# A change to a kernel

A Trainium2 kernel in Tile for eight cores. Each change is traced through the code before it is run; then its result is given, and at the end why.

## The kernel

This version passes the check below.

~~~python
import math
import ml_dtypes
import numpy as np
import concourse.bass as bass
from concourse import mybir
BF = mybir.dt.bfloat16
F32 = mybir.dt.float32
I32 = mybir.dt.int32
I16 = mybir.dt.int16
ALU = mybir.AluOpType
ACTF = mybir.ActivationFunctionType
AX = mybir.AxisListType
ALLC = ("core_a", "core_b", "hbm")
SHIFTROW = -56.0
BIG = 1024.0
NPAIR = 9
def input_shard_spec():
    return {
        "L0_attn_x": ("core_a", None, None),
        "L0_ffn_w_gating": (None, None, ALLC),
        "L0_ffn_w_linear": (ALLC, None),
        "L1_ffn_w_gate_up": (ALLC, None),
        "L1_ffn_w_proj": (None, ALLC),
        "L1_attn_wq": (ALLC, None),
        "L1_attn_wk": (ALLC, None),
        "L1_attn_wv": (ALLC, None),
        "L1_attn_wo": (ALLC, None),
    }
def _pair_block(j, i):
    return j - i if i <= j else i - j - 1
def _tables():
    inv = 1.0 / (10000.0 ** (np.arange(0, 8, 2, dtype=np.float32) / np.float32(8)))
    pos = np.arange(1024, dtype=np.float32)
    fr = np.outer(pos, inv.astype(np.float32)).astype(np.float32)
    cos = np.repeat(np.cos(fr), 2, axis=-1).astype(np.float32)
    sin = np.repeat(np.sin(fr), 2, axis=-1).astype(np.float32)
    sin[:, 0::2] *= -1.0
    tab = np.zeros((4, 128, NPAIR, 18), np.float32)
    for j in range(4):
        for i in range(NPAIR):
            b = _pair_block(j, i)
            tab[j, :, i, 0:8] = cos[b * 128:(b + 1) * 128]
            tab[j, :, i, 8:16] = sin[b * 128:(b + 1) * 128]
            tab[j, :, i, 16] = 1.0 if i <= j else 0.0
            tab[j, :, i, 17] = 0.0 if i <= j else 1.0
    return tab
def kernel(tc, ins, outs):
    nc = tc.nc
    out = outs[0]
    tab_d = nc.inline_tensor(_tables(), name="c_tab")
    k_idx = np.arange(128)
    cst = np.zeros((128, 256), np.float32)
    cst[:, 0:128] = np.eye(128)
    cst[:, 128:256] = (k_idx[:, None] <= k_idx[None, :]).astype(np.float32)
    cst_d = nc.inline_tensor(cst.astype(ml_dtypes.bfloat16), name="c_cst")
    slot = np.arange(128) % 8
    onehot = (slot[None, :] == np.arange(8)[:, None]).astype(np.float32)
    msk = np.zeros((128, 640), np.float32)
    for j in range(4):
        msk[32 * j:32 * j + 8, 0:128] = onehot
        msk[32 * j:32 * j + 8, 128:640] = np.tile(-BIG * (1.0 - onehot), (1, 4))
    msk_d = nc.inline_tensor(msk.astype(ml_dtypes.bfloat16), name="c_msk")
    wo_scr = nc.dram_tensor("wo_scr", [256, 256], BF)
    qkv_scr = [nc.dram_tensor("qkv_scr%d" % w, [256, 256], BF) for w in range(3)]
    pid_s = nc.sync.partition_id() % 4
    pid_a = nc.scalar.partition_id() % 4
    pid_g = nc.gpsimd.partition_id() % 4
    pid_v = nc.vector.partition_id() % 4
    def ind(pj, i):
        return (pj * (-1) + (i + 7)) >> 3
    def block(pj, i):
        if i == 0:
            return pj
        if i >= 4:
            return pj * (-1) + (i - 1)
        t = ind(pj, i)
        return (pj + (-i)) + t * (pj * (-2) + (2 * i - 1))
    from contextlib import ExitStack
    with ExitStack() as es:
        sb = es.enter_context(tc.tile_pool(name="sb", bufs=1))
        wk_pool = es.enter_context(tc.tile_pool(name="wk", bufs=2))
        pP = es.enter_context(tc.tile_pool(name="pP", bufs=10))
        ps = es.enter_context(tc.tile_pool(name="ps", bufs=1, space=bass.MemoryType.PSUM))
        ET = mybir.EngineType
        es.enter_context(tc.manual_schedule(engines={ET.PE, ET.Activation, ET.DVE, ET.Pool}))
        def st_tile(shape, dt=F32, name="st"):
            return ps.tile(shape, dt, tag="st", bufs=3, name=name)
        def mm_tile(shape, dt=F32, name="mm"):
            return ps.tile(shape, dt, tag="mm", bufs=1, name=name)
        V = nc.vector
        S = nc.scalar
        G = nc.gpsimd
        PE = nc.tensor
        xs = sb.tile([128, NPAIR, 256], BF, name="xs")
        xin = ins["L0_attn_x"]
        def load_x(eng, pj, i):
            b = block(pj, i)
            if not isinstance(b, int):
                b = b.with_bounds(min_val=0, max_val=7)
            eng.dma_start(out=xs[:, i, :], in_=xin[0, bass.ds(b * 128, 128), :])
        tab = sb.tile([128, NPAIR, 18], F32, name="tab")
        cstt = sb.tile([128, 256], BF, name="cstt")
        wkv = sb.tile([128, 2, 128], BF, name="wkv")
        wq = sb.tile([128, 2, 256], BF, name="wq")
        brow = sb.tile([128, 640], BF, name="brow")
        wo = sb.tile([128, 2, 256], BF, name="wo")
        raw0 = sb.tile([128, 768], BF, name="raw0")
        raw1 = sb.tile([128, 768], BF, name="raw1")
        raw2 = sb.tile([128, 256], BF, name="raw2")
        epst = sb.tile([128, 1], F32, name="epst")
        V.memset(epst[:], 1e-5)
        dum = sb.tile([128, 4], F32, name="dum")
        S.activation(dum[:, 0:1], epst[:], ACTF.Sqrt)
        mhalf = sb.tile([128, 4], F32, name="mhalf")
        kpad = sb.tile([128, NPAIR, 8, 32], BF, name="kpad")
        S.memzero(kpad[:, 1:8].rearrange("p a b d -> p (a b d)"))
        V.memset(brow[:], 0.0)
        WQE = nc.gpsimd
        WQE.dma_start(out=cstt[:], in_=cst_d[:, :])
        WQE.dma_start(out=wkv[:, :, 0:64], in_=ins["L0_attn_Wk"].rearrange("(c p) n -> p c n", p=128))
        WQE.dma_start(out=wkv[:, :, 64:128], in_=ins["L0_attn_Wv"].rearrange("(c p) n -> p c n", p=128))
        WQE.dma_start(out=wq[:], in_=ins["L0_attn_Wq"].rearrange("(c p) n -> p c n", p=128))
        bias = lambda nm, o, n: nc.sync.dma_start(out=brow[0:1, o:o + n], in_=ins[nm][:].unsqueeze(0))
        load_x(nc.sync, pid_s, 0)
        load_x(nc.scalar, pid_a, 8)
        nc.gpsimd.dma_start(out=tab[:], in_=tab_d[bass.ds(pid_g, 1), :, :, :].rearrange("a p t c -> (a p) t c"))
        load_x(nc.scalar, pid_a, 5)
        load_x(nc.sync, pid_s, 4)
        bias("L0_attn_bk", 0, 64)
        bias("L0_attn_bv", 64, 64)
        bias("L0_attn_bq", 128, 256)
        load_x(nc.sync, pid_s, 6)
        load_x(nc.sync, pid_s, 7)
        load_x(nc.gpsimd, pid_g, 1)
        load_x(nc.gpsimd, pid_g, 2)
        load_x(nc.sync, pid_s, 3)
        r0 = raw0[:, 0:512].rearrange("p (g c n) -> p g c n", g=2, c=2)
        for g in range(2):
            G.dma_start(out=r0[:, g], in_=ins["L0_ffn_w_gating"][g].rearrange("(c p) n -> p c n", p=128))
        G.dma_start(out=raw0[:, 512:768], in_=ins["L0_ffn_w_linear"][:, :])
        nc.sync.dma_start(out=raw1[:, 0:512].rearrange("p (c n) -> p c n", c=2), in_=ins["L1_ffn_w_gate_up"].rearrange("(c p) n -> p c n", p=128))
        nc.sync.dma_start(out=raw1[:, 512:768].rearrange("p (c n) -> p c n", c=2), in_=ins["L1_ffn_w_proj"].rearrange("(c p) n -> p c n", p=128))
        for w, nm in enumerate(("L1_attn_wq", "L1_attn_wk", "L1_attn_wv", "L1_attn_wo")):
            nc.sync.dma_start(out=raw2[32 * w:32 * w + 32, :], in_=ins[nm][:, :])
        nc.sync.dma_start(out=wo[:], in_=ins["L0_attn_Wo"].rearrange("(c p) n -> p c n", p=128))
        nc.sync.dma_start(out=brow[0:1, 384:640], in_=ins["L0_attn_bo"][:].unsqueeze(0))
        mskt = sb.tile([128, 640], BF, name="mskt")
        nc.sync.dma_start(out=mskt[:], in_=msk_d[:, :])
        ident = cstt[:, 0:128]
        tri = cstt[:, 128:256]
        ones = sb.tile([128, 128], BF, name="ones")
        V.memset(ones[:], 0.0)
        V.memset(ones[0:1, :], 1.0)
        zrow = sb.tile([1, 512], BF, name="zrow")
        V.memset(zrow[:], 0.0)
        onec = sb.tile([128, 1], BF, name="onec")
        V.memset(onec[:], 1.0)
        qpad = sb.tile([128, 2, 8, 4, 32], BF, name="qpad")
        V.memset(kpad[:, 0::8], 0.0)
        G.memset(mhalf[:], -0.5)
        V.memset(qpad[:].rearrange("p a b c d -> p (a b c d)"), 0.0)
        V.memset(qpad[:, :, :, :, 8], SHIFTROW)
        V.memset(kpad[:, 0::8, :, 8], 1.0)
        V.memset(kpad[:, 1:8, :, 8], 1.0)
        mv = sb.tile([128, NPAIR, 2], F32, name="mv")
        rstd = sb.tile([128, NPAIR], F32, name="rstd")
        nmr = sb.tile([128, NPAIR], F32, name="nmr")
        xn = sb.tile([128, NPAIR, 256], BF, name="xn")
        xnT = sb.tile([128, NPAIR, 2, 128], BF, name="xnT")
        qT = sb.tile([128, 2, 2, 4, 128], BF, name="qT")
        kT = sb.tile([128, NPAIR, 2, 128], BF, name="kT")
        vab = sb.tile([128, NPAIR, 8, 18], BF, name="vab")
        qsel = sb.tile([128, 3, 2, 4, 128], BF, name="qsel")
        mA = tab[:, :, 16:17]
        mB = tab[:, :, 17:18]
        def stats(t):
            st6 = wk_pool.tile([128, 6], F32, tag="st6", bufs=4, name="st6")
            V.bn_stats(st6[:], xs[:, t, :])
            V.bn_aggr(mv[:, t, :], st6[:])
        def pool_rsqrt(dst, var, n, add):
            a = wk_pool.tile([128, n], F32, tag="nwa", name="nwa")
            G.tensor_scalar(out=a[:], in0=var, scalar1=1.0, scalar2=add, op0=ALU.mult, op1=ALU.add)
            G.tensor_tensor(out=dst, in0=a[:], in1=mhalf[:, 0:n], op=ALU.pow)
        def xnorm(eng, t, dst=None):
            eng.tensor_scalar(out=xn[:, t, :] if dst is None else dst, in0=xs[:, t, :], scalar1=mv[:, t, 0:1], scalar2=rstd[:, t:t + 1], op0=ALU.subtract, op1=ALU.mult)
        def swap_rope(src, tabs, dst, shape, tagp):
            t1 = wk_pool.tile([128] + shape, F32, tag=tagp + "1", name="t1")
            t2 = wk_pool.tile([128] + shape, F32, tag=tagp + "2", name="t2")
            V.tensor_tensor(out=t1[:], in0=src, in1=tabs(0, 8, 1), op=ALU.mult)
            ix = (slice(None),) * len(shape)
            for e in range(2):
                V.tensor_tensor(out=t2[ix + (slice(e, None, 2),)], in0=src[ix + (slice(1 - e, None, 2),)], in1=tabs(8 + e, 16, 2), op=ALU.mult)
            V.tensor_tensor(out=dst, in0=t1[:], in1=t2[:], op=ALU.add)
        def kv_mm(pk, a, t):
            for kc in range(2):
                PE.matmul(pk[:, a, 0:128], lhsT=xnT[:, t, kc, :], rhs=wkv[:, kc, :], start=(kc == 0), stop=False)
            PE.matmul(pk[:, a, 0:128], lhsT=ones[:], rhs=brow[:, 0:128], start=False, stop=True)
        def sl(t0, T, step):
            return slice(t0, t0 + (T - 1) * step + 1, step)
        def k_side(pk, t0, T, step):
            ts = sl(t0, T, step)
            kv = pk[:, 0:T, 0:64].rearrange("p t (h d) -> p t h d", d=8)
            swap_rope(kv, lambda a, b, st: tab[:, ts, a:b:st].unsqueeze(2).to_broadcast([128, T, 8, (b - a + st - 1) // st]), kpad[:, ts, :, 0:8], [T, 8, 8], "rk%d" % T)
        def v_side(pk, t0, T, step, halves):
            ts = sl(t0, T, step)
            vv = pk[:, 0:T, 64:128].rearrange("p t (h d) -> p t h d", d=8)
            if "A" in halves:
                V.tensor_tensor(out=vab[:, ts, :, 0:8], in0=vv, in1=mA[:, ts].unsqueeze(2).to_broadcast([128, T, 8, 8]), op=ALU.mult)
            if "B" in halves:
                V.tensor_tensor(out=vab[:, ts, :, 9:17], in0=vv, in1=mB[:, ts].unsqueeze(2).to_broadcast([128, T, 8, 8]), op=ALU.mult)
        def k_tr(ptk, a, t):
            for s in range(2):
                PE.transpose(ptk[:, a, s, :], kpad[:, t, 4 * s:4 * s + 4, :].rearrange("p j d -> p (j d)"), ident)
        def e4m3(src, dst, n, minexp, tagp, bufs=2):
            e = wk_pool.tile([128, n], BF, tag=tagp + "e", bufs=bufs, name="e")
            V.tensor_scalar(out=e[:].bitcast(I16), in0=src.bitcast(I16), scalar1=0x7F80, scalar2=None, op0=ALU.bitwise_and)
            V.tensor_scalar(out=e[:], in0=e[:], scalar1=float(2.0 ** minexp), scalar2=1.5 * 2.0 ** 4, op0=ALU.max, op1=ALU.mult)
            t = wk_pool.tile([128, n], BF, tag=tagp + "t", bufs=bufs, name="t")
            V.tensor_tensor(out=t[:], in0=src, in1=e[:], op=ALU.add)
            V.tensor_tensor(out=dst, in0=t[:], in1=e[:], op=ALU.subtract)
        pay0 = sb.tile([128, 768], BF, name="pay0")
        pay1 = sb.tile([128, 1024], BF, name="pay1")
        gat0 = sb.tile([128, 8, 768], BF, name="gat0")
        gat1 = sb.tile([128, 8, 1024], BF, name="gat1")
        def weights0_a():
            e = sb.tile([128, 768], BF, name="w8e")
            V.tensor_scalar(out=e[:].bitcast(I16), in0=raw0[:].bitcast(I16), scalar1=0x7F80, scalar2=None, op0=ALU.bitwise_and)
            V.tensor_scalar(out=e[:], in0=e[:], scalar1=float(2.0 ** -6), scalar2=1.5 * 2.0 ** 4, op0=ALU.max, op1=ALU.mult)
            w0[0] = e
        def weights0_b():
            e = w0[0]
            t = sb.tile([128, 768], BF, name="w8t")
            G.tensor_tensor(out=t[:], in0=raw0[:], in1=e[:], op=ALU.add)
            G.tensor_tensor(out=pay0[:], in0=t[:], in1=e[:], op=ALU.subtract)
            G.tensor_scalar(out=pay0[:, 512:768], in0=pay0[:, 512:768], scalar1=0.5, scalar2=1.0, op0=ALU.mult, op1=ALU.mult)
        own = (0, 8)
        for t in own:
            stats(t)
            S.activation(rstd[:, t:t + 1], mv[:, t, 1:2], ACTF.Sqrt, bias=epst[:])
        pt2 = mm_tile([128, 2, 2, 128], BF, name="pt2")
        for a, t in enumerate(own):
            V.reciprocal(rstd[:, t:t + 1], rstd[:, t:t + 1])
            xnorm(V, t)
            for c in range(2):
                PE.transpose(pt2[:, a, c, :], xn[:, t, c * 128:(c + 1) * 128], ident)
        V.tensor_copy(out=xnT[:, 0], in_=pt2[:, 0])
        S.copy(out=xnT[:, 8], in_=pt2[:, 1])
        S.activation(dum[:, 1:2], epst[:], ACTF.Exp)
        stats(4)
        stats(5)
        wqp = wq[:].rearrange("p c (s j g d) -> p c s g j d", s=2, j=4, g=4)
        bqp = brow[:, 128:384].rearrange("p (s j g d) -> p s g j d", s=2, j=4, g=4)
        pa = st_tile([128, 2, 512], F32, name="pa")
        def q_mm(c):
            for s in range(2):
                o = pa[:, c, 128 * s:128 * s + 128].rearrange("p (g j d) -> p g j d", g=4, j=4)
                for kc in range(2):
                    PE.matmul(o, lhsT=xnT[:, own[c], kc, :], rhs=wqp[:, kc, s], start=(kc == 0), stop=False)
                PE.matmul(o, lhsT=ones[:], rhs=bqp[:, s], start=False, stop=True)
        def kv_own(c):
            for kc in range(2):
                PE.matmul(pa[:, c, 256:384], lhsT=xnT[:, own[c], kc, :], rhs=wkv[:, kc, :], start=(kc == 0), stop=False)
            PE.matmul(pa[:, c, 256:384], lhsT=ones[:], rhs=brow[:, 0:128], start=False, stop=True)
        def q_rope(c, s0, n):
            swap_rope(pa[:, c, 128 * s0:128 * s0 + 128 * n].rearrange("p (x d) -> p x d", d=8), lambda a, b, st: tab[:, own[c], a:b:st].unsqueeze(1).to_broadcast([128, 16 * n, (b - a + st - 1) // st]),
                      qpad[:, c, 4 * s0:4 * s0 + 4 * n, :, 0:8].rearrange("p x j d -> p (x j) d"), [16 * n, 8], "rq%d" % n)
        def k_own(c):
            kv = pa[:, c, 256:320].rearrange("p (h d) -> p h d", d=8)
            swap_rope(kv, lambda x, y, st: tab[:, own[c], x:y:st].unsqueeze(1).to_broadcast([128, 8, (y - x + st - 1) // st]), kpad[:, own[c], :, 0:8], [8, 8], "rko")
        def v_own(c):
            V.tensor_tensor(out=vab[:, own[c], :, 9 * c:9 * c + 8], in0=pa[:, c, 320:384].rearrange("p (h d) -> p h d", d=8), in1=(mB if c else mA)[:, own[c]].unsqueeze(1).to_broadcast([128, 8, 8]), op=ALU.mult)
        def q_tr(ptq, c, s0, n):
            for x in range(4 * s0, 4 * s0 + 4 * n):
                PE.transpose(ptq[:, x, :], qpad[:, c, x].rearrange("p j d -> p (j d)"), ident)
        kv_own(0)
        q_mm(0)
        kv_own(1)
        q_mm(1)
        k_own(0)
        ptk0 = ps.tile([128, 2, 2, 128], BF, tag="acc", name="ptk0")
        k_tr(ptk0, 0, 0)
        q_rope(0, 0, 1)
        ptq0 = mm_tile([128, 8, 128], BF, name="ptq0")
        q_tr(ptq0, 0, 0, 1)
        S.copy(out=kT[:, 0], in_=ptk0[:, 0])
        S.copy(out=qT[:, 0, 0], in_=ptq0[:, 0:4])
        q_rope(0, 1, 1)
        stats(6)
        stats(7)
        pool_rsqrt(rstd[:, 4:8], mv[:, 4:8, 1], 4, 1e-5)
        G.tensor_copy(out=vab[:, :, :, 8], in_=mA.to_broadcast([128, NPAIR, 8]))
        G.tensor_copy(out=vab[:, :, :, 17], in_=mB.to_broadcast([128, NPAIR, 8]))
        w0 = {}
        def own8a():
            q_tr(ptq0, 0, 1, 1)
            V.tensor_copy(out=qT[:, 0, 1], in_=ptq0[:, 4:8])
            k_own(1)
            q_rope(1, 0, 2)
        def own8b():
            k_tr(ptk0, 1, 8)
            ptq1 = mm_tile([128, 8, 128], BF, name="ptq1")
            q_tr(ptq1, 1, 0, 2)
            weights0_a()
            V.tensor_copy(out=kT[:, 8], in_=ptk0[:, 1])
            V.tensor_copy(out=qT[:, 1].rearrange("p s g n -> p (s g) n"), in_=ptq1[:])
            for t in (4, 5):
                xnorm(V, t)
        def xn67():
            for t in (6, 7):
                xnorm(V, t)
            v_own(0)
            v_own(1)
        def q_select():
            for i in (1, 2, 3):
                ci = ind(pid_v, i).with_bounds(min_val=0, max_val=1)
                V.tensor_copy(out=qsel[:, i - 1].rearrange("p s g n -> p (s g n)"), in_=qT[:, bass.ds(ci, 1)].rearrange("p c s g n -> p (c s g n)"))
        oN = sb.tile([128, 2, 256], BF, name="oN")
        oT = sb.tile([128, 2, 256], BF, name="oT")
        last_pair = 3
        accs = {}
        def s_exp(m, s, i):
            sps = [st_tile([128, 2, 512], name="sp") for _ in range(2)]
            for j in range(4):
                if i == 0:
                    q_op = qT[32 * j:32 * j + 9, 0, s]
                elif i >= 4:
                    q_op = qT[32 * j:32 * j + 9, 1, s]
                else:
                    q_op = qsel[32 * j:32 * j + 9, i - 1, s]
                PE.matmul(sps[j // 2][:, j % 2, :], lhsT=kT[32 * j:32 * j + 9, i, s, :], rhs=q_op.rearrange("p g n -> p (g n)"), start=True, stop=True)
            Ps = []
            for jj in range(2):
                P = pP.tile([128, 2, 4, 128], BF, tag="P", name="P")
                S.activation(P[:].rearrange("p a g n -> p (a g n)"), sps[jj][:].rearrange("p a n -> p (a n)"), ACTF.Exp, scale=1.0 / math.sqrt(8.0))
                Ps.append(P)
            return Ps
        def mask(P, eng):
            eng.tensor_tensor(out=P[:].rearrange("p a g n -> p (a g) n"), in0=P[:].rearrange("p a g n -> p (a g) n"), in1=tri.unsqueeze(1).to_broadcast([128, 8, 128]), op=ALU.mult)
        def acc_init(s):
            accs[s] = ps.tile([128, 16, 18], F32, tag="acc", name="acc%d" % s)
            PE.matmul(accs[s][:].rearrange("p a b -> p (a b)"), lhsT=zrow[:, 0:128], rhs=zrow[:, 0:288], start=True, stop=False, skip_group_check=True)
        def pv(s, i, jj, P):
            lo, hi = (0, 9) if i == 0 else ((9, 18) if i >= 4 else (0, 18))
            for a in range(2):
                j = jj * 2 + a
                for g in range(4):
                    PE.matmul(accs[s][:, j * 4 + g, lo:hi], lhsT=P[:, a, g, :], rhs=vab[:, i, s * 4 + j, lo:hi], start=False, stop=(i == last_pair), skip_group_check=True)
        def attn_out(s):
            av = accs[s][:].rearrange("p h (c e) -> p h c e", c=2)
            rec = wk_pool.tile([128, 16, 2], F32, tag="rec", name="rec")
            V.reciprocal(rec[:], av[:, :, :, 8])
            for c in range(2):
                V.tensor_tensor(out=oN[:, c, 128 * s:128 * s + 128].rearrange("p (h d) -> p h d", d=8), in0=av[:, :, c, 0:8], in1=rec[:, :, c:c + 1].to_broadcast([128, 16, 8]), op=ALU.mult)
        def attn_tr(s, tile_fn):
            pto = tile_fn([128, 2, 128], BF, name="pto")
            for c in range(2):
                PE.transpose(pto[:, c, :], oN[:, c, 128 * s:128 * s + 128], ident)
            V.tensor_copy(out=oT[:, s, :], in_=pto[:].rearrange("p c n -> p (c n)"))
        ob = {}
        def others_tr(t0, T):
            p = mm_tile([128, T, 2, 128], BF, name="pt2b")
            for a in range(T):
                for c in range(2):
                    PE.transpose(p[:, a, c, :], xn[:, t0 + a, c * 128:(c + 1) * 128], ident)
            V.tensor_copy(out=xnT[:, t0:t0 + T], in_=p[:])
        def others_mm(t0, T):
            pk = mm_tile([128, 4, 128], F32, name="pk")
            for a in range(T):
                kv_mm(pk, a, t0 + a)
            k_side(pk, t0, T, 1)
            v_side(pk, t0, T, 1, "AB" if t0 < 4 else "B")
        def others_kt(t0, T):
            ptk = mm_tile([128, T, 2, 128], BF, name="ptk")
            for a in range(T):
                k_tr(ptk, a, t0 + a)
            V.tensor_copy(out=kT[:, t0:t0 + T], in_=ptk[:])
        def others_late():
            for t in (1, 2, 3):
                stats(t)
            pool_rsqrt(rstd[:, 1:4], mv[:, 1:4, 1], 3, 1e-5)
        def others_xn():
            for t in (1, 2, 3):
                xnorm(V, t)
        hold = []
        def weights1():
            w3 = raw1[:].rearrange("p (g n) -> p g n", n=64)
            sc = sb.tile([128, 12], F32, name="sc")
            V.tensor_reduce(out=sc[:], in_=w3, axis=AX.X, op=ALU.add, apply_absolute_value=True)
            scb = sb.tile([128, 12], BF, name="scb")
            V.tensor_scalar(out=scb[:], in0=sc[:], scalar1=1.0 / 64.0, scalar2=1e-8, op0=ALU.mult, op1=ALU.max)
            hold.append(scb)
            rsc = sb.tile([128, 12], F32, name="rsc")
            V.reciprocal(rsc[:], scb[:])
            wn = sb.tile([128, 12, 64], F32, name="wn")
            G.tensor_tensor(out=wn[:], in0=w3, in1=rsc[:].unsqueeze(2).to_broadcast([128, 12, 64]), op=ALU.mult)
            hold.append(wn)
        def weights1_b():
            wn, scb = hold[1], hold[0]
            wa = sb.tile([128, 12, 64], BF, name="wa")
            wb = sb.tile([128, 12, 64], BF, name="wb")
            V.tensor_scalar(out=wa[:], in0=wn[:], scalar1=0.501953125, scalar2=None, op0=ALU.is_gt)
            V.tensor_scalar(out=wb[:], in0=wn[:], scalar1=-0.501953125, scalar2=None, op0=ALU.is_lt)
            G.tensor_tensor(out=wa[:], in0=wa[:], in1=wb[:], op=ALU.subtract)
            what = sb.tile([128, 12, 64], BF, name="what")
            G.tensor_tensor(out=what[:], in0=wa[:], in1=scb[:].unsqueeze(2).to_broadcast([128, 12, 64]), op=ALU.mult)
            hold.append(what)
        def weights1_t():
            whf = hold[2][:].rearrange("p g n -> p (g n)")
            pt = mm_tile([128, 8, 128], BF, name="pt")
            for hb in range(2):
                for kc in range(2):
                    PE.transpose(pt[:, hb * 2 + kc, :], whf[:, hb * 256 + kc * 128:hb * 256 + kc * 128 + 128], ident)
            for dc in range(2):
                PE.transpose(pt[:, 4 + dc, :], whf[:, 512 + dc * 128:512 + dc * 128 + 128], ident)
            for kc in range(2):
                PE.transpose(pt[:, 6 + kc, :], raw2[:, kc * 128:kc * 128 + 128], ident)
            V.tensor_copy(out=pay1[:], in_=pt[:].rearrange("p a b -> p (a b)"))
        def gather0():
            with tc.collective(replica_groups=[list(range(8))], shared_outs=[gat0[:]], sems=1) as cc:
                (ra,) = cc.sems
                ia = cc.remote_dma_broadcast_einops(gat0[:], pay0[:], remote_sem=ra, repeat="R p f -> S p R f")
                cc.wait_inc(ra, ia, acquire=[gat0[:]])
        def gather1():
            with tc.collective(replica_groups=[list(range(8))], shared_outs=[gat1[:]], sems=1) as cc:
                (rb,) = cc.sems
                ib = cc.remote_dma_broadcast_einops(gat1[:], pay1[:], remote_sem=rb, repeat="R p f -> S p R f")
                cc.wait_inc(rb, ib, acquire=[gat1[:]])
        wg = gat0[:, :, 0:512].rearrange("p r (g c n) -> p r g c n", g=2, c=2)
        wlin = gat0[:, :, 512:768]
        wgu = gat1[:, :, 0:512].rearrange("p r (h c n) -> p r h c n", h=2, c=2)
        wpr = gat1[:, :, 512:768]
        wat = gat1[:, :, 768:1024].rearrange("p r (c w n) -> p r c w n", c=2, w=4)
        wat2 = sb.tile([128, 2, 4, 256], BF, name="wat2")
        woT = sb.tile([128, 16, 256], BF, name="woT")
        def l1_weights():
            for kc in range(2):
                G.tensor_copy(out=wat2[:, kc].rearrange("p w (r n) -> p w r n", r=8), in_=wat[:, :, kc].rearrange("p r w n -> p w r n"))
            nc.sync.dma_start(out=wo_scr[:, :].rearrange("(c p) n -> p c n", p=128), in_=wat2[:, :, 3, :])
            for j in range(4):
                nc.sync.dma_start(out=woT[32 * j:32 * j + 16], in_=wo_scr[:, :].rearrange("(h d) o -> d h o", d=16))
        xq = sb.tile([128, 2, 256], BF, name="xq")
        xqT = sb.tile([128, 2, 256], BF, name="xqT")
        actq = sb.tile([128, 8, 256], BF, name="actq")
        ffi = []
        def ffn0_in():
            xf = wk_pool.tile([128, 2, 256], F32, tag="xf", bufs=1, name="xf")
            for c, t in enumerate(own):
                xnorm(G, t, xf[:, c])
            ffi.append(xf)
        def ffn0_in_b():
            xf = ffi[0]
            e = wk_pool.tile([128, 2, 256], F32, tag="xe", bufs=1, name="xe")
            V.tensor_scalar(out=e[:].bitcast(I32), in0=xf[:].bitcast(I32), scalar1=0x7F800000, scalar2=None, op0=ALU.bitwise_and)
            V.tensor_scalar(out=e[:], in0=e[:], scalar1=2.0 ** -6, scalar2=1.5 * 2.0 ** 20, op0=ALU.max, op1=ALU.mult)
            G.tensor_tensor(out=xf[:], in0=xf[:], in1=e[:], op=ALU.add)
            G.tensor_tensor(out=xq[:], in0=xf[:], in1=e[:], op=ALU.subtract)
        def ffn0_in_t():
            ptx = mm_tile([128, 2, 2, 128], BF, name="ptx")
            for c in range(2):
                for kc in range(2):
                    PE.transpose(ptx[:, kc, c, :], xq[:, c, kc * 128:(kc + 1) * 128], ident)
            V.tensor_copy(out=xqT[:], in_=ptx[:].rearrange("p k c n -> p k (c n)"))
        gu0 = {}
        def ffn0_mm(h2, gu):
            pg = mm_tile([128, 2, 256], F32, name="pg")
            for a in range(2):
                hb = h2 * 2 + a
                for kc in range(2):
                    PE.matmul(pg[:, a, :], lhsT=wg[:, hb, gu, kc, :], rhs=xqT[:, kc, :], start=(kc == 0), stop=(kc == 1))
            dst = wk_pool.tile([128, 2, 256], BF, tag="gu%d" % gu, name="gu")
            gu0[(h2, gu)] = dst
            V.tensor_copy(out=dst[:], in_=pg[:])
        def ffn0_tanh(h2):
            gb = gu0[(h2, 0)]
            w1 = wk_pool.tile([128, 2, 256], BF, tag="w1", name="w1")
            G.tensor_tensor(out=w1[:], in0=gb[:], in1=gb[:], op=ALU.mult)
            G.tensor_scalar(out=w1[:], in0=w1[:], scalar1=0.044715, scalar2=1.0, op0=ALU.mult, op1=ALU.add)
            G.tensor_tensor(out=w1[:], in0=w1[:], in1=gb[:], op=ALU.mult)
            gu0[(h2, 3)] = w1
        def ffn0_tanh2(h2):
            th = wk_pool.tile([128, 2, 256], F32, tag="th", name="th")
            S.activation(th[:], gu0[(h2, 3)][:], ACTF.Tanh, scale=math.sqrt(2.0 / math.pi))
            gu0[(h2, 2)] = th
        def ffn0_act(h2):
            gb, ub, th = (gu0[(h2, x)] for x in range(3))
            g2 = wk_pool.tile([128, 2, 256], BF, tag="g2", name="g2")
            V.scalar_tensor_tensor(out=g2[:], in0=th[:], scalar=1.0, in1=gb[:], op0=ALU.add, op1=ALU.mult)
            V.tensor_tensor(out=g2[:], in0=g2[:], in1=ub[:], op=ALU.mult)
            e4m3(g2[:].rearrange("p a n -> p (a n)"), actq[:, 2 * h2:2 * h2 + 2, :].rearrange("p a n -> p (a n)"), 512, -5.0, "a8")
        xw = {}
        def px_w(h2):
            if h2 == 0:
                xw[0] = mm_tile([128, 2, 256], F32, name="px")
            px = xw[0]
            for c in range(2):
                for hb in (2 * h2, 2 * h2 + 1):
                    PE.matmul(px[:, c, :], lhsT=actq[:, hb, c * 128:(c + 1) * 128], rhs=wlin[:, hb, :], start=(hb == 0 and c == 0), stop=False, skip_group_check=True)
        def px_o(s):
            px = xw[0]
            for c in range(2):
                PE.matmul(px[:, c, :], lhsT=oT[:, s, c * 128:(c + 1) * 128], rhs=wo[:, s, :], start=False, stop=(s == 1), skip_group_check=True)
                if s == 0:
                    PE.matmul(px[:, c, :], lhsT=ones[:], rhs=brow[:, 384:640], start=False, stop=False, skip_group_check=True)
        dg = {}
        dgpv = lambda m, jj: pv(seq[m][0], seq[m][1], jj, dg[m][jj])
        hooks = {
            0: [own8a],
            1: [own8b, weights0_b, gather0, lambda: others_tr(4, 2)],
            2: [xn67, lambda: others_mm(4, 2), lambda: others_kt(4, 2), lambda: others_tr(6, 2), lambda: acc_init(0), lambda: mask(dg[0][0], G)],
            3: [lambda: others_mm(6, 2), lambda: others_kt(6, 2), lambda: mask(dg[0][1], V), others_late, lambda: mask(dg[2][0], G)],
            4: [lambda: mask(dg[2][1], V), others_xn, lambda: mask(dg[1][0], G)],
            5: [lambda: dgpv(0, 0), lambda: dgpv(0, 1), lambda: others_tr(1, 3), lambda: mask(dg[1][1], G), q_select],
            6: [lambda: others_mm(1, 3), lambda: dgpv(2, 0), lambda: dgpv(2, 1), ffn0_in],
            7: [lambda: others_kt(1, 3), ffn0_in_b],
            8: [ffn0_in_t, lambda: ffn0_mm(0, 0), lambda: mask(dg[3][0], V), lambda: ffn0_tanh(0)],
            9: [lambda: ffn0_mm(0, 1), lambda: ffn0_tanh2(0), lambda: mask(dg[3][1], V), weights1],
            10: [lambda: ffn0_mm(1, 0), lambda: ffn0_tanh(1), lambda: ffn0_act(0)],
            11: [lambda: attn_out(0), lambda: ffn0_mm(1, 1), lambda: ffn0_tanh2(1), weights1_b],
            12: [lambda: acc_init(1), lambda: ffn0_mm(2, 0), lambda: ffn0_tanh(2), lambda: ffn0_act(1)],
            13: [lambda: dgpv(1, 0), lambda: dgpv(1, 1), lambda: ffn0_mm(2, 1), lambda: ffn0_tanh2(2)],
            14: [lambda: dgpv(3, 0), lambda: dgpv(3, 1), lambda: ffn0_mm(3, 0), lambda: ffn0_tanh(3), lambda: ffn0_act(2)],
            15: [lambda: ffn0_mm(3, 1), lambda: ffn0_tanh2(3), weights1_t, gather1],
            16: [lambda: attn_tr(0, mm_tile), lambda: ffn0_act(3), lambda: px_w(0), lambda: px_w(1)],
            17: [lambda: px_w(2), lambda: px_o(0), l1_weights],
        }
        pre = {}
        seq = [(0, 0), (1, 0), (0, 8), (1, 8)]
        seq += [(s, i) for s in range(2) for i in (4, 5, 6, 7, 1, 2, 3)]
        pend = []
        for m, (s, i) in enumerate(seq):
            for fn in pre.get(m, ()):
                fn()
            Ps = s_exp(m, s, i)
            if m < 4:
                dg[m] = Ps
            else:
                pend += [(s, i, jj, Ps[jj]) for jj in range(2)]
            while len(pend) > (2 if m != 11 else 2):
                if pend[0][0] == 1 and 1 not in accs:
                    break
                pv(*pend.pop(0))
            for fn in hooks.get(m, ()):
                fn()
        for p in pend:
            pv(*p)
        attn_out(1)
        px_w(3)
        attn_tr(1, st_tile)
        px_o(1)
        px = xw[0]
        x1 = sb.tile([128, 2, 256], F32, name="x1")
        mv1 = sb.tile([128, 2, 2], F32, name="mv1")
        for c in range(2):
            V.tensor_tensor(out=x1[:, c, :], in0=px[:, c, :], in1=xs[:, 8 * c, :], op=ALU.add)
        sts = [wk_pool.tile([128, 6], F32, tag="st6", bufs=4, name="st6b") for _ in range(2)]
        for c in range(2):
            V.bn_stats(sts[c][:], x1[:, c, :])
        for c in range(2):
            V.bn_aggr(mv1[:, c, :], sts[c][:])
        rs1 = sb.tile([128, 2], F32, name="rs1")
        pool_rsqrt(rs1[:], mv1[:, :, 1], 2, 1e-5)
        xb = sb.tile([128, 2, 256], BF, name="xb")
        pt3 = mm_tile([128, 2, 2, 128], BF, name="pt3")
        for c in range(2):
            V.tensor_scalar(out=xb[:, c, :], in0=x1[:, c, :], scalar1=mv1[:, c, 0:1], scalar2=rs1[:, c:c + 1], op0=ALU.subtract, op1=ALU.mult)
            for kc in range(2):
                PE.transpose(pt3[:, kc, c, :], xb[:, c, kc * 128:(kc + 1) * 128], ident)
        xbT = sb.tile([128, 2, 256], BF, name="xbT")
        V.tensor_copy(out=xbT[:, 0], in_=pt3[:, 0].rearrange("p c n -> p (c n)"))
        S.copy(out=xbT[:, 1], in_=pt3[:, 1].rearrange("p c n -> p (c n)"))
        q2 = sb.tile([128, 3, 16, 64], BF, name="q2")
        qkvT = sb.tile([128, 3, 2, 256], BF, name="qkvT")
        qeng = {1: nc.sync, 0: nc.sync, 2: nc.gpsimd}
        for w in (1, 0, 2):
            pw = st_tile([128, 2, 256], F32, name="pw")
            for b in range(2):
                for kc in range(2):
                    PE.matmul(pw[:, b, :], lhsT=wat2[:, kc, w, 128 * b:128 * b + 128], rhs=xbT[:, kc, :], start=(kc == 0), stop=(kc == 1))
            if w == 1:
                S.copy(out=qkvT[:, w], in_=pw[:])
            else:
                V.tensor_copy(out=qkvT[:, w], in_=pw[:])
            qeng[w].dma_start(out=qkv_scr[w].rearrange("(b p) t -> p b t", p=128), in_=qkvT[:, w])
        for w in (1, 0, 2):
            for j in range(4):
                (nc.gpsimd if w == 2 or j == 3 else nc.sync).dma_start(out=q2[32 * j:32 * j + 16, w], in_=qkv_scr[w][:, 64 * j:64 * j + 64].rearrange("(h d) t -> d h t", d=16))
        hT = sb.tile([128, 8, 256], BF, name="hT")
        h2T = sb.tile([128, 8, 256], BF, name="h2T")
        for u in range(4):
            pg = st_tile([128, 2, 2, 256], F32, name="pg1")
            for x in range(2):
                b = 2 * u + x
                for gu in range(2):
                    for kc in range(2):
                        PE.matmul(pg[:, gu, x, :], lhsT=wgu[:, gu * 4 + b // 2, b % 2, kc, :], rhs=xbT[:, kc, :], start=(kc == 0), stop=(kc == 1))
            th = wk_pool.tile([128, 2, 256], F32, tag="th", name="th1")
            S.activation(th[:], pg[:, 0], ACTF.Tanh, scale=0.5)
            gg = wk_pool.tile([128, 2, 256], F32, tag="xf", bufs=1, name="gg1")
            V.scalar_tensor_tensor(out=gg[:], in0=th[:], scalar=1.0, in1=pg[:, 0], op0=ALU.add, op1=ALU.mult)
            V.tensor_tensor(out=hT[:, 2 * u:2 * u + 2, :], in0=gg[:], in1=pg[:, 1], op=ALU.mult)
        for u in range(4):
            S.activation(h2T[:, 2 * u:2 * u + 2, :], hT[:, 2 * u:2 * u + 2, :], ACTF.Square)
        vg = sb.tile([128, 32, 17], BF, name="vg")
        V.memset(vg[:, :, 16:17], 1.0)
        def lane(w, j, a, rows):
            return q2[32 * j:32 * j + rows, w].rearrange("p h t -> p (h t)")[:, a::8]
        def s1(ah):
            tiles = [st_tile([128, 2, 4, 128], name="sp1") for _ in range(2)]
            for j in range(4):
                PE.matmul(tiles[j // 2][:, j % 2].rearrange("p a n -> p (a n)"), lhsT=mskt[32 * j:32 * j + 8, 0:128], rhs=mskt[32 * j:32 * j + 8, 128:640], start=True, stop=False, skip_group_check=True)
            for a4 in range(4):
                for j in range(4):
                    PE.matmul(tiles[j // 2][:, j % 2, a4, :], lhsT=lane(1, j, ah * 4 + a4, 16), rhs=lane(0, j, ah * 4 + a4, 16), start=False, stop=True, skip_group_check=True)
            res = []
            for jp in range(2):
                P = pP.tile([128, 8, 128], BF, tag="P", name="P1")
                S.activation(P[:], tiles[jp][:].rearrange("p a b n -> p (a b) n"), ACTF.Exp, scale=0.25)
                res.append(P)
            return res
        prr = ps.tile([128, 2], F32, tag="acc", name="prr")
        pf = mm_tile([128, 2, 256], F32, name="pf")
        for c in range(2):
            for b in range(8):
                PE.matmul(prr[:, c:c + 1], lhsT=h2T[:, b, c * 128:(c + 1) * 128], rhs=onec[:], start=(b == 0), stop=(b == 7))
        for c in range(2):
            for b in range(8):
                PE.matmul(pf[:, c, :], lhsT=hT[:, b, c * 128:(c + 1) * 128], rhs=wpr[:, b, :], start=(b == 0), stop=(b == 7))
        rr = sb.tile([128, 2], F32, name="rr")
        rv = sb.tile([128, 2], F32, name="rv")
        eps = float(np.finfo(np.float32).eps)
        V.tensor_scalar(out=rv[:], in0=prr[:], scalar1=1.0 / 1024.0, scalar2=4.0 * eps, op0=ALU.mult, op1=ALU.add)
        G.tensor_tensor(out=rr[:], in0=rv[:], in1=mhalf[:, 0:2], op=ALU.pow)
        xf1 = sb.tile([128, 2, 256], F32, name="xf1")
        for c in range(2):
            V.scalar_tensor_tensor(out=xf1[:, c, :], in0=pf[:, c, :], scalar=rr[:, c:c + 1], in1=x1[:, c, :], op0=ALU.mult, op1=ALU.add)
        P1 = {0: s1(0)}
        pvst = st_tile([128, 2, 512], F32, name="pv01")
        pvs = [pvst[:, 0, 0:128], pvst[:, 1, 0:128], mm_tile([128, 128], F32, name="pv2")[:], ps.tile([128, 128], F32, tag="acc", name="pv3")[:]]
        for g in range(32):
            j, a = g % 4, g // 4
            PE.matmul(pvs[j][:, 16 * a:16 * a + 16], lhsT=lane(2, j, a, 16), rhs=ident[32 * j:32 * j + 16, 32 * j:32 * j + 16], start=True, stop=True)
        for j in range(4):
            V.tensor_copy(out=vg[:, 8 * j:8 * j + 8, 0:16], in_=pvs[j].rearrange("p (a d) -> p a d", d=16))
        P1[1] = s1(1)
        po = st_tile([128, 2, 512], F32, name="po")
        po2 = ps.tile([128, 8, 128], BF, tag="acc", name="po2")
        V.memset(po2[:].rearrange("p a b -> p (a b)").bitcast(F32), 0.0)
        o2T = sb.tile([128, 16, 8, 8], BF, name="o2T")
        for ah in range(2):
            for jp in range(2):
                pp = po[:, ah, 136 * jp:136 * jp + 136].rearrange("p (x e) -> p x e", e=17)
                for x in range(8):
                    j, a = jp * 2 + x // 4, ah * 4 + x % 4
                    PE.matmul(pp[:, x, :], lhsT=P1[ah][jp][:, x, :], rhs=vg[:, j * 8 + a, :], start=True, stop=True)
            pp = po[:, ah, 0:272].rearrange("p (x e) -> p x e", e=17)
            r2 = wk_pool.tile([128, 16, 1], F32, tag="r2", name="r2")
            V.reciprocal(r2[:], pp[:, :, 16:17])
            ob = wk_pool.tile([128, 16, 16], BF, tag="ob", name="ob")
            V.tensor_tensor(out=ob[:], in0=pp[:, :, 0:16], in1=r2[:].to_broadcast([128, 16, 16]), op=ALU.mult)
            for x in range(16):
                j, a = x // 4, ah * 4 + x % 4
                PE.transpose(po2[32 * j:32 * j + 16, a, :], ob[:, x, :], ident)
            V.tensor_copy(out=o2T[:, :, :, 4 * ah:4 * ah + 4].rearrange("p h i a -> p a h i"), in_=po2[:, 4 * ah:4 * ah + 4].rearrange("p a (h i) -> p a h i", i=8)) if ah == 0 else S.copy(out=o2T[:, :, :, 4 * ah:4 * ah + 4].rearrange("p h i a -> p a h i"), in_=po2[:, 4 * ah:4 * ah + 4].rearrange("p a (h i) -> p a h i", i=8))
        pws = st_tile([128, 2, 512], name="pw2")
        for h in range(16):
            for j in range(4):
                PE.matmul(pws[64 * (j % 2):64 * (j % 2) + 64, j // 2, 0:256], lhsT=o2T[32 * j:32 * j + 16, h].rearrange("p i a -> p (i a)"), rhs=woT[32 * j:32 * j + 16, h, :], start=(h == 0), stop=(h == 15))
        yo = sb.tile([128, 2, 256], BF, name="yo")
        V.tensor_tensor(out=yo[:], in0=pws[:, :, 0:256], in1=xf1[:], op=ALU.add)
        every = sb.tile([128, 8, 512], BF, name="every")
        with tc.collective(replica_groups=[list(range(8))], shared_outs=[every[:]], sems=1) as cc:
            (rc,) = cc.sems
            inc = cc.remote_dma_broadcast_einops(every[:], yo[:].rearrange("p c n -> p (c n)"), remote_sem=rc, repeat="R p f -> S p R f")
            cc.wait_inc(rc, inc, acquire=[every[:]])
        ev = every[:].rearrange("p r (c n) -> p r c n", c=2)
        engs = (nc.sync, nc.scalar, nc.gpsimd)
        for b in range(2):
            engs[b].dma_start(out=out[b, 0:512, :].rearrange("(j p) n -> p j n", p=128), in_=ev[:, 4 * b:4 * b + 4, 0, :])
        for b in range(2):
            for j in range(4):
                engs[(b + 2 * j) % 3].dma_start(out=out[b, (7 - j) * 128:(8 - j) * 128, :], in_=ev[:, 4 * b + j, 1, :])
~~~

## The check

Each version is built for the chip and then run in the instruction-level simulator with its race detector on. The run must end, and the outputs must be finite and agree with the reference within bounds. A version can fail by a data race, a semaphore race, a deadlock, NaN or inf, wrong values, a read of memory that it has not written, or a refusal by the build. The simulator fills memory that was never written with NaN and refuses most reads of bytes that still belong to an earlier tile. Tile gives a tile its slot at its first write; tiles of one tag take their slots in the order in which the code first writes them, while other ready work may be reordered; a deadlock over slots is found when the kernel is built.

## Change 1, to the kernel above

~~~diff
--- before.py
+++ after.py
@@ -113,8 +113,8 @@
         S.activation(dum[:, 0:1], epst[:], ACTF.Sqrt)
         mhalf = sb.tile([128, 4], F32, name="mhalf")
         kpad = sb.tile([128, NPAIR, 8, 32], BF, name="kpad")
+        S.memzero(brow[:])
         S.memzero(kpad[:, 1:8].rearrange("p a b d -> p (a b d)"))
-        V.memset(brow[:], 0.0)
         WQE = nc.gpsimd
         WQE.dma_start(out=cstt[:], in_=cst_d[:, :])
         WQE.dma_start(out=wkv[:, :, 0:64], in_=ins["L0_attn_Wk"].rearrange("(c p) n -> p c n", p=128))
@@ -131,13 +131,13 @@
         bias("L0_attn_bq", 128, 256)
         load_x(nc.sync, pid_s, 6)
         load_x(nc.sync, pid_s, 7)
-        load_x(nc.gpsimd, pid_g, 1)
-        load_x(nc.gpsimd, pid_g, 2)
         load_x(nc.sync, pid_s, 3)
         r0 = raw0[:, 0:512].rearrange("p (g c n) -> p g c n", g=2, c=2)
         for g in range(2):
             G.dma_start(out=r0[:, g], in_=ins["L0_ffn_w_gating"][g].rearrange("(c p) n -> p c n", p=128))
         G.dma_start(out=raw0[:, 512:768], in_=ins["L0_ffn_w_linear"][:, :])
+        load_x(nc.gpsimd, pid_g, 1)
+        load_x(nc.gpsimd, pid_g, 2)
         nc.sync.dma_start(out=raw1[:, 0:512].rearrange("p (c n) -> p c n", c=2), in_=ins["L1_ffn_w_gate_up"].rearrange("(c p) n -> p c n", p=128))
         nc.sync.dma_start(out=raw1[:, 512:768].rearrange("p (c n) -> p c n", c=2), in_=ins["L1_ffn_w_proj"].rearrange("(c p) n -> p c n", p=128))
         for w, nm in enumerate(("L1_attn_wq", "L1_attn_wk", "L1_attn_wv", "L1_attn_wo")):
@@ -151,7 +151,7 @@
         ones = sb.tile([128, 128], BF, name="ones")
         V.memset(ones[:], 0.0)
         V.memset(ones[0:1, :], 1.0)
-        zrow = sb.tile([1, 512], BF, name="zrow")
+        zrow = sb.tile([1, 128], BF, name="zrow")
         V.memset(zrow[:], 0.0)
         onec = sb.tile([128, 1], BF, name="onec")
         V.memset(onec[:], 1.0)
@@ -250,32 +250,34 @@
         stats(5)
         wqp = wq[:].rearrange("p c (s j g d) -> p c s g j d", s=2, j=4, g=4)
         bqp = brow[:, 128:384].rearrange("p (s j g d) -> p s g j d", s=2, j=4, g=4)
-        pa = st_tile([128, 2, 512], F32, name="pa")
+        pa = [st_tile([128, 2, 512], F32, name="pa%d" % c) for c in range(2)]
         def q_mm(c):
             for s in range(2):
-                o = pa[:, c, 128 * s:128 * s + 128].rearrange("p (g j d) -> p g j d", g=4, j=4)
+                o = pa[c][:, 1, 128 * s:128 * s + 128].rearrange("p (g j d) -> p g j d", g=4, j=4)
                 for kc in range(2):
                     PE.matmul(o, lhsT=xnT[:, own[c], kc, :], rhs=wqp[:, kc, s], start=(kc == 0), stop=False)
                 PE.matmul(o, lhsT=ones[:], rhs=bqp[:, s], start=False, stop=True)
         def kv_own(c):
             for kc in range(2):
-                PE.matmul(pa[:, c, 256:384], lhsT=xnT[:, own[c], kc, :], rhs=wkv[:, kc, :], start=(kc == 0), stop=False)
-            PE.matmul(pa[:, c, 256:384], lhsT=ones[:], rhs=brow[:, 0:128], start=False, stop=True)
+                PE.matmul(pa[c][:, 0, 0:128], lhsT=xnT[:, own[c], kc, :], rhs=wkv[:, kc, :], start=(kc == 0), stop=False)
+            PE.matmul(pa[c][:, 0, 0:128], lhsT=ones[:], rhs=brow[:, 0:128], start=False, stop=True)
         def q_rope(c, s0, n):
-            swap_rope(pa[:, c, 128 * s0:128 * s0 + 128 * n].rearrange("p (x d) -> p x d", d=8), lambda a, b, st: tab[:, own[c], a:b:st].unsqueeze(1).to_broadcast([128, 16 * n, (b - a + st - 1) // st]),
+            swap_rope(pa[c][:, 1, 128 * s0:128 * s0 + 128 * n].rearrange("p (x d) -> p x d", d=8), lambda a, b, st: tab[:, own[c], a:b:st].unsqueeze(1).to_broadcast([128, 16 * n, (b - a + st - 1) // st]),
                       qpad[:, c, 4 * s0:4 * s0 + 4 * n, :, 0:8].rearrange("p x j d -> p (x j) d"), [16 * n, 8], "rq%d" % n)
         def k_own(c):
-            kv = pa[:, c, 256:320].rearrange("p (h d) -> p h d", d=8)
+            kv = pa[c][:, 0, 0:64].rearrange("p (h d) -> p h d", d=8)
             swap_rope(kv, lambda x, y, st: tab[:, own[c], x:y:st].unsqueeze(1).to_broadcast([128, 8, (y - x + st - 1) // st]), kpad[:, own[c], :, 0:8], [8, 8], "rko")
         def v_own(c):
-            V.tensor_tensor(out=vab[:, own[c], :, 9 * c:9 * c + 8], in0=pa[:, c, 320:384].rearrange("p (h d) -> p h d", d=8), in1=(mB if c else mA)[:, own[c]].unsqueeze(1).to_broadcast([128, 8, 8]), op=ALU.mult)
+            V.tensor_tensor(out=vab[:, own[c], :, 9 * c:9 * c + 8], in0=pa[c][:, 0, 64:128].rearrange("p (h d) -> p h d", d=8), in1=(mB if c else mA)[:, own[c]].unsqueeze(1).to_broadcast([128, 8, 8]), op=ALU.mult)
         def q_tr(ptq, c, s0, n):
             for x in range(4 * s0, 4 * s0 + 4 * n):
                 PE.transpose(ptq[:, x, :], qpad[:, c, x].rearrange("p j d -> p (j d)"), ident)
+        w0 = {}
         kv_own(0)
         q_mm(0)
         kv_own(1)
         q_mm(1)
+        weights0_a()
         k_own(0)
         ptk0 = ps.tile([128, 2, 2, 128], BF, tag="acc", name="ptk0")
         k_tr(ptk0, 0, 0)
@@ -285,22 +287,22 @@
         S.copy(out=kT[:, 0], in_=ptk0[:, 0])
         S.copy(out=qT[:, 0, 0], in_=ptq0[:, 0:4])
         q_rope(0, 1, 1)
+        v_own(0)
         stats(6)
         stats(7)
         pool_rsqrt(rstd[:, 4:8], mv[:, 4:8, 1], 4, 1e-5)
         G.tensor_copy(out=vab[:, :, :, 8], in_=mA.to_broadcast([128, NPAIR, 8]))
         G.tensor_copy(out=vab[:, :, :, 17], in_=mB.to_broadcast([128, NPAIR, 8]))
-        w0 = {}
         def own8a():
             q_tr(ptq0, 0, 1, 1)
             V.tensor_copy(out=qT[:, 0, 1], in_=ptq0[:, 4:8])
             k_own(1)
             q_rope(1, 0, 2)
+            v_own(1)
         def own8b():
             k_tr(ptk0, 1, 8)
             ptq1 = mm_tile([128, 8, 128], BF, name="ptq1")
             q_tr(ptq1, 1, 0, 2)
-            weights0_a()
             V.tensor_copy(out=kT[:, 8], in_=ptk0[:, 1])
             V.tensor_copy(out=qT[:, 1].rearrange("p s g n -> p (s g) n"), in_=ptq1[:])
             for t in (4, 5):
@@ -308,8 +310,6 @@
         def xn67():
             for t in (6, 7):
                 xnorm(V, t)
-            v_own(0)
-            v_own(1)
         def q_select():
             for i in (1, 2, 3):
                 ci = ind(pid_v, i).with_bounds(min_val=0, max_val=1)
@@ -338,7 +338,7 @@
             eng.tensor_tensor(out=P[:].rearrange("p a g n -> p (a g) n"), in0=P[:].rearrange("p a g n -> p (a g) n"), in1=tri.unsqueeze(1).to_broadcast([128, 8, 128]), op=ALU.mult)
         def acc_init(s):
             accs[s] = ps.tile([128, 16, 18], F32, tag="acc", name="acc%d" % s)
-            PE.matmul(accs[s][:].rearrange("p a b -> p (a b)"), lhsT=zrow[:, 0:128], rhs=zrow[:, 0:288], start=True, stop=False, skip_group_check=True)
+            PE.matmul(accs[s][:].rearrange("p a b -> p (a b)"), lhsT=zrow[:], rhs=brow[0:1, 0:288], start=True, stop=False, skip_group_check=True)
         def pv(s, i, jj, P):
             lo, hi = (0, 9) if i == 0 else ((9, 18) if i >= 4 else (0, 18))
             for a in range(2):
@@ -357,23 +357,33 @@
                 PE.transpose(pto[:, c, :], oN[:, c, 128 * s:128 * s + 128], ident)
             V.tensor_copy(out=oT[:, s, :], in_=pto[:].rearrange("p c n -> p (c n)"))
         ob = {}
+        def o_tile(t0, shape, dt, name):
+            if t0 == 6:
+                return ps.tile(shape, dt, tag="acc", name=name)
+            return mm_tile(shape, dt, name=name)
         def others_tr(t0, T):
-            p = mm_tile([128, T, 2, 128], BF, name="pt2b")
+            p = o_tile(t0, [128, T, 2, 128], BF, "pt2b")
             for a in range(T):
                 for c in range(2):
                     PE.transpose(p[:, a, c, :], xn[:, t0 + a, c * 128:(c + 1) * 128], ident)
-            V.tensor_copy(out=xnT[:, t0:t0 + T], in_=p[:])
+            ob[t0] = p
+        def others_ev(t0, T):
+            V.tensor_copy(out=xnT[:, t0:t0 + T], in_=ob[t0][:])
         def others_mm(t0, T):
-            pk = mm_tile([128, 4, 128], F32, name="pk")
+            pk = o_tile(t0, [128, T, 128], F32, "pk")
+            ob[t0] = pk
             for a in range(T):
                 kv_mm(pk, a, t0 + a)
-            k_side(pk, t0, T, 1)
-            v_side(pk, t0, T, 1, "AB" if t0 < 4 else "B")
+        def others_rope(t0, T):
+            k_side(ob[t0], t0, T, 1)
+            v_side(ob[t0], t0, T, 1, "AB" if t0 < 4 else "B")
         def others_kt(t0, T):
-            ptk = mm_tile([128, T, 2, 128], BF, name="ptk")
+            ptk = o_tile(t0, [128, T, 2, 128], BF, "ptk")
             for a in range(T):
                 k_tr(ptk, a, t0 + a)
-            V.tensor_copy(out=kT[:, t0:t0 + T], in_=ptk[:])
+            ob[t0] = ptk
+        def others_ke(t0, T):
+            V.tensor_copy(out=kT[:, t0:t0 + T], in_=ob[t0][:])
         def others_late():
             for t in (1, 2, 3):
                 stats(t)
@@ -504,22 +514,22 @@
         dg = {}
         dgpv = lambda m, jj: pv(seq[m][0], seq[m][1], jj, dg[m][jj])
         hooks = {
-            0: [own8a],
-            1: [own8b, weights0_b, gather0, lambda: others_tr(4, 2)],
-            2: [xn67, lambda: others_mm(4, 2), lambda: others_kt(4, 2), lambda: others_tr(6, 2), lambda: acc_init(0), lambda: mask(dg[0][0], G)],
-            3: [lambda: others_mm(6, 2), lambda: others_kt(6, 2), lambda: mask(dg[0][1], V), others_late, lambda: mask(dg[2][0], G)],
-            4: [lambda: mask(dg[2][1], V), others_xn, lambda: mask(dg[1][0], G)],
-            5: [lambda: dgpv(0, 0), lambda: dgpv(0, 1), lambda: others_tr(1, 3), lambda: mask(dg[1][1], G), q_select],
-            6: [lambda: others_mm(1, 3), lambda: dgpv(2, 0), lambda: dgpv(2, 1), ffn0_in],
-            7: [lambda: others_kt(1, 3), ffn0_in_b],
-            8: [ffn0_in_t, lambda: ffn0_mm(0, 0), lambda: mask(dg[3][0], V), lambda: ffn0_tanh(0)],
-            9: [lambda: ffn0_mm(0, 1), lambda: ffn0_tanh2(0), lambda: mask(dg[3][1], V), weights1],
+            0: [own8a, weights0_b, gather0, ffn0_in],
+            1: [own8b, lambda: others_tr(4, 2)],
+            2: [lambda: others_ev(4, 2), xn67, lambda: others_mm(4, 2), lambda: others_tr(6, 2), lambda: others_rope(4, 2), lambda: others_ev(6, 2), lambda: mask(dg[0][0], G)],
+            3: [lambda: others_kt(4, 2), lambda: others_mm(6, 2), lambda: others_ke(4, 2), lambda: others_rope(6, 2), lambda: mask(dg[2][0], G)],
+            4: [lambda: others_kt(6, 2), lambda: mask(dg[0][1], V), lambda: others_ke(6, 2), others_late, lambda: mask(dg[2][1], V), lambda: acc_init(0), lambda: mask(dg[1][0], G)],
+            5: [others_xn, lambda: others_tr(1, 3), lambda: others_ev(1, 3), lambda: dgpv(0, 0), lambda: dgpv(0, 1), ffn0_in_b, lambda: mask(dg[1][1], G)],
+            6: [lambda: others_mm(1, 3), lambda: others_rope(1, 3), lambda: dgpv(2, 0), lambda: dgpv(2, 1), q_select, lambda: mask(dg[3][0], G)],
+            7: [lambda: others_kt(1, 3), lambda: others_ke(1, 3), weights1, lambda: mask(dg[3][1], G)],
+            8: [ffn0_in_t, lambda: ffn0_mm(0, 0)],
+            9: [lambda: ffn0_tanh(0), lambda: ffn0_mm(0, 1), weights1_b, lambda: ffn0_tanh2(0)],
             10: [lambda: ffn0_mm(1, 0), lambda: ffn0_tanh(1), lambda: ffn0_act(0)],
-            11: [lambda: attn_out(0), lambda: ffn0_mm(1, 1), lambda: ffn0_tanh2(1), weights1_b],
+            11: [lambda: attn_out(0), lambda: ffn0_mm(1, 1), lambda: ffn0_tanh2(1)],
             12: [lambda: acc_init(1), lambda: ffn0_mm(2, 0), lambda: ffn0_tanh(2), lambda: ffn0_act(1)],
             13: [lambda: dgpv(1, 0), lambda: dgpv(1, 1), lambda: ffn0_mm(2, 1), lambda: ffn0_tanh2(2)],
             14: [lambda: dgpv(3, 0), lambda: dgpv(3, 1), lambda: ffn0_mm(3, 0), lambda: ffn0_tanh(3), lambda: ffn0_act(2)],
-            15: [lambda: ffn0_mm(3, 1), lambda: ffn0_tanh2(3), weights1_t, gather1],
+            15: [lambda: ffn0_mm(3, 1), weights1_t, gather1, lambda: ffn0_tanh2(3)],
             16: [lambda: attn_tr(0, mm_tile), lambda: ffn0_act(3), lambda: px_w(0), lambda: px_w(1)],
             17: [lambda: px_w(2), lambda: px_o(0), l1_weights],
         }
~~~

### Trace

1. Hunks in order.
 - `brow` zeroing moves from `V.memset` to `S.memzero`, ahead of the `kpad` zeroing.
 - The gpsimd `load_x` calls for blocks 1 and 2 move behind the `raw0` loads.
 - `zrow` shrinks to [1,128].
 - `pa` becomes two tag-`st` tiles of [128,2,512] F32. Bank 0 holds k/v and bank 1 holds q.
 - `w0`, `weights0_a`, `v_own(0)` and `v_own(1)` move earlier.
 - `acc_init` takes its `rhs` from `brow[0:1, 0:288]`.
 - The `others_*` functions split into PE and DVE halves that share `ob[t0]`; for t0=6 the tiles use tag `acc`.
 - The hook table is reordered for `gather0`, `ffn0_in`, `acc_init(0)`, `weights1`, `weights1_b`, the masks and `q_select`.

2. `brow`. Is it zero before the bias DMAs land? `S.memzero(brow[:])` precedes each `bias(...)` in the code and they overlap on row 0, so Tile tracks the write-after-write. Rows 1 to 127 are still zeroed, so `ones` (only row 0 set) times `brow` reads written bytes. `memzero` on the scalar engine is already used for `kpad`.

3. `load_x` order. Blocks 1 and 2 are first read by `others_late` in hook 4, through `xs[:, t, :]`, and that read is tracked. The loads only arrive later; every slice of `xs` is still loaded.

4. `zrow`. The sole reader is `acc_init`: `lhsT=zrow[:]` is [1,128] and `rhs=brow[0:1, 0:288]` is [1,288], so K=1, both start at partition 0, both are BF. Could the product be other than zero? Columns 0..63 hold bk, 64..127 bv, 128..383 bq, all finite inputs, so 0 times each is a zero of either sign. The output is 288 fp32 = 1152 B, inside one bank, and `start=True` clears that bank's bits. The following pv matmuls with `start=False` add onto zero. The later `bo` load covers columns 384..639, disjoint.

5. PSUM size. `st` has 3 slots of 4 KiB = 6 banks, `mm` 1, `acc` 1: 8 in all, unchanged. The `acc` tiles for t0=6: [128,2,2,128] BF = 1 KiB and [128,2,128] F32 = 1 KiB. For t0=1 the `mm` tiles are 1536 B each. All fit a bank.

6. `st` slots. pa0 takes A and pa1 takes B. `s_exp(0)` writes its first tile into C and its second needs A. Who frees A? The last reader of pa0 is `v_own(0)`, now placed after `q_rope(0, 1, 1)` and before the loop. Nothing on DVE ahead of it needs `s_exp(0)`: it needs `pa`, `tab` and, for `weights0_a`, `raw0`. `s_exp(1)` needs B: pa1's readers `k_own(1)`, `q_rope(1, 0, 2)` and `v_own(1)` all sit in hook 0, and the DVE copy ahead of them waits on `q_tr(ptq0, 0, 1, 1)`, issued on PE before `s_exp(1)`. Had `v_own` stayed in `xn67` (hook 2), PE would have waited on DVE work that itself needs later PE work; the move to hook 0 removes that.

7. pa arithmetic. In `pa[c]` the kv output is bank 0 columns 0:128; k reads 0:64 and v reads 64:128. Formerly 256:384 split at 320, the same halves. q uses bank 1 columns 0:256. Each `start` clears bits in its bank only after the previous group finished, and groups use disjoint columns, so no open sum is lost.

8. `weights0_a` early. `w0 = {}` now stands before the call, so the name exists. `raw0` is filled by gpsimd DMAs issued earlier with no dependence on DVE. This can only stall DVE.

9. `vab`. `v_own(0)` writes columns 0:8 of block 0 and `v_own(1)` columns 9:17 of block 8. The Pool copies write columns 8 and 17. `pv` reads 0:9 for i=0 and 9:18 for i>=4; all are written.

10. `ob` aliasing for t0=4, as the hooks run: `others_tr` stores pt2b (hook 1), `others_ev` reads it (2), `others_mm` stores pk (2), `others_rope` reads it (2), `others_kt` stores ptk (3), `others_ke` reads it (3). For t0=6: tr, ev in 2; mm, rope in 3; kt, ke in 4. For t0=1: 5, 6, 7. Each reader gets the right tile. The later rebinding of `ob` to a tile comes after all hooks.

11. `acc` slot order: ptk0, pt2b(6), pk(6), ptk(6), acc0, acc1. ptk0's last read is the kT[:,8] copy in `own8b` (hook 1). Each t0=6 tile has its DVE reader coded before the next first write. In hook 4 `acc_init(0)` follows `others_ke(6, 2)`, whose DVE predecessors (`others_rope(6, 2)`, `mask(dg[0][1], V)`) need only earlier PE and ACT work.

12. Is `acc_init(0)` in hook 4 too late? `dgpv(0, 0)` is in hook 5. At m=4 `pend` has 2 entries and nothing pops; at m=5 it has 4 and two pop, after hook 4. So no pv runs before the accumulator exists.

13. `mm` order: pt2, ptq0, ptq1, pt2b(4), pk(4), ptk(4), pt2b(1), pk(1), ptk(1), ptx, pg... PE in hook 2 issues mm(4), then tr(6), while DVE runs ev(4), xn67, rope(4), ev(6). mm(4) waits on ev(4), tr(6) on xn67, and neither DVE step waits on later PE work. In hook 3 kt(4) waits on rope(4). No cycle.

14. Operands before s_exp: kT[4:6] ready in hook 3 for m=4,5; kT[6:8] in hook 4 for m=6,7; kT[1:4] in hook 7 and `qsel` in hook 6 for m=8..10. Masks before pv: dg0 in hooks 2 and 4 (used 5), dg2 in 3 and 4 (used 6), dg1 in 4 and 5 (used 13), dg3 in 6 and 7 (used 14).

15. P slots: m=0..4 fill 10. At m=5 the Exp waits for pv of m=4, which PE issues after the m=5 score matmuls; those use free `st` slots. PE can reach it, since `acc_init(0)` and its predecessors need no Exp of m=5. At m=13: 4 dg tiles plus 6 = 10, and pops follow.

16. FFN and weights. `ffn0_in` in hook 0 reads `xs`, `mv`, `rstd` of blocks 0 and 8, written before the loop; its tag `xf` has one live tile until `gg1`. `ffn0_in_b` is in 5 and `ffn0_in_t` in 8. `weights1` (7) appends scb, wn; `weights1_b` (9) appends `what` as `hold[2]`; `weights1_t` (15) reads it. `ffn0_tanh(0)` precedes `ffn0_tanh2(0)` in hook 9, and `ffn0_act(0)` is in 10.

17. `gather0` in hook 0 follows `weights0_b`, which completes `pay0`. `gat0` has no earlier user, and all cores run the same Pool order. The internals of the collective's wait are not printed; nothing ahead of it depends on its result.

18. Weighing: no fault was met. The riskiest new access is the second tile of `s_exp(0)` and the first of `s_exp(1)`, reusing the pa slots; it is closed by `v_own(0)` before the loop and `v_own(1)` in `own8a`. The `acc` reuse is closed by `acc_init(0)` after `others_ke(6, 2)`. The forecast is a pass.

Verdict before the run: it passes the check (chance of passing: 88 in 100).

### Result

The version passed the check.

## Why change 1 passed

A near version read memory that it had not written, or went out of bounds:

~~~text
concourse.bass_interp.WorkerFailure: Worker process crashed during simulation: 1 (exit code 1), 2 (exit code 1), 3 (exit code 1), 4 (exit code 1), 5 (exit code 1), 6 (exit code 1), 7 (exit code 1)
Worker 1 raised RuntimeError: Attempt to read data for sbuf tensor kT_184 (id: 30) accessed memory that's uninitialized
(The other workers' errors are in this exception's `raised`, and on stderr.)
~~~

From that version to this one:

~~~diff
--- before.py
+++ after.py
@@ -520,8 +520,8 @@
             3: [lambda: others_kt(4, 2), lambda: others_mm(6, 2), lambda: others_ke(4, 2), lambda: others_rope(6, 2), lambda: mask(dg[2][0], G)],
             4: [lambda: others_kt(6, 2), lambda: mask(dg[0][1], V), lambda: others_ke(6, 2), others_late, lambda: mask(dg[2][1], V), lambda: acc_init(0), lambda: mask(dg[1][0], G)],
-            5: [lambda: dgpv(0, 0), lambda: dgpv(0, 1), others_xn, ffn0_in_b, lambda: mask(dg[1][1], G)],
-            6: [lambda: others_tr(1, 3), lambda: others_ev(1, 3), lambda: dgpv(2, 0), lambda: dgpv(2, 1), q_select, lambda: mask(dg[3][0], G)],
-            7: [lambda: others_mm(1, 3), lambda: others_rope(1, 3), weights1, lambda: mask(dg[3][1], G)],
-            8: [lambda: others_kt(1, 3), lambda: others_ke(1, 3), ffn0_in_t, lambda: ffn0_mm(0, 0)],
+            5: [others_xn, lambda: others_tr(1, 3), lambda: others_ev(1, 3), lambda: dgpv(0, 0), lambda: dgpv(0, 1), ffn0_in_b, lambda: mask(dg[1][1], G)],
+            6: [lambda: others_mm(1, 3), lambda: others_rope(1, 3), lambda: dgpv(2, 0), lambda: dgpv(2, 1), q_select, lambda: mask(dg[3][0], G)],
+            7: [lambda: others_kt(1, 3), lambda: others_ke(1, 3), weights1, lambda: mask(dg[3][1], G)],
+            8: [ffn0_in_t, lambda: ffn0_mm(0, 0)],
             9: [lambda: ffn0_tanh(0), lambda: ffn0_mm(0, 1), weights1_b, lambda: ffn0_tanh2(0)],
             10: [lambda: ffn0_mm(1, 0), lambda: ffn0_tanh(1), lambda: ffn0_act(0)],
~~~

The place most easily broken is the split that puts the `kT` write for blocks 1 to 3 into its own function, `others_ke`, while the hook table is reordered. In `seq`, m=4 to 7 are blocks 4 to 7 of s=0, and m=8 is block 1. `s_exp(8)` reads `kT[32 * j:32 * j + 9, i, s, :]` with i=1. The loop calls `s_exp` first and runs `hooks.get(m, ())` afterwards, so block 1 of `kT` must be written by hook 7 at the latest.

Here hook 7 holds `lambda: others_kt(1, 3), lambda: others_ke(1, 3)`, and `others_ke` writes `kT[:, t0:t0 + T]`, blocks 1 to 3. The steps before it stand in order: `others_tr(1, 3)` and `others_ev(1, 3)` in hook 5, then `others_mm(1, 3)` and `others_rope(1, 3)` in hook 6.

The near version ran this chain, from `others_tr(1, 3)` on, one hook later, with `others_ke(1, 3)` in hook 8. The reads of `s_exp(8)` then preceded the only write of those bytes in code order, so no dependency could make them wait. The message names `kT_184` as uninitialized and gives no index, but block 1 at m=8 is the only read of `kT` that the near version places before its write: block 0 is written before the loop, block 8 in hook 1 for m=2, and blocks 4 to 7 in hooks 3 and 4 for m=4 to 7. The rule comes from the code's order and the message.

On a chip. No chip run of this version is shown, and a pass in the simulator leaves that open.

The trace in hindsight. The forecast was right. Step 14 decided it: "kT[1:4] in hook 7 and `qsel` in hook 6 for m=8..10" is the line whose `kT` half the near version broke; its `q_select` stood in hook 6 too. Step 10 fixes the hooks as 5, 6, 7 for t0=1, and step 12 has `acc_init(0)` in hook 4 before the first pop at m=5; both recount correctly. Step 6's result holds, since no deadlock over `st` slots arose, but its fixed binding of tiles to slots does not. In the kernel before the change, `pa` kept its `st` slot until `v_own` in `xn67` (hook 2), behind DVE copies in `own8b` that need PE work issued after `s_exp(1)`. That kernel passes, so `s_exp(1)` was not bound to the slot of `pa` and could take one freed by an Exp of `s_exp(0)`. The claim in step 6 that PE would have waited in a cycle had `v_own` stayed in `xn67` is therefore not borne out, and step 18 leans on the same binding. Step 17 rested on collective internals that are not printed. The pass settles, for the simulator, the doubts over slots in steps 6, 11, 13 and 15."}

To carry over. When a software-pipelined hook table is reordered and a producer is split in two, check for each tile that the half that writes it runs in a hook before the iteration whose leading call reads it.
